# A change to a kernel

A Trainium2 kernel in Tile for eight cores. Each change is traced through the code before it is run; then its result is given, and at the end why.

## The inputs

From the reference program:

~~~python
kernel_name = 'mk_early_fusion_d1_tok_img1024_r4_79979d'
~~~

The reference program's inputs, by name, type and shape, before any split over the cores:

~~~text
x: bfloat16 [16, 3, 96, 96]
txt: bfloat16 [16, 77, 256]
L0_tok_W: bfloat16 [768, 256]
L0_tok_b: bfloat16 [256]
L0_tok_cls_token: bfloat16 [1, 1, 256]
L0_tok_pos_embedding: bfloat16 [1, 37, 256]
L0_tok_gamma: bfloat16 [256]
L0_tok_beta: bfloat16 [256]
L0_attn_W_dq: bfloat16 [128, 256]
L0_attn_W_uq: bfloat16 [256, 128]
L0_attn_W_dkv: bfloat16 [128, 256]
L0_attn_W_uk: bfloat16 [256, 128]
L0_attn_W_uv: bfloat16 [256, 128]
L0_attn_W_o: bfloat16 [256, 256]
L0_ffn_w_gate: bfloat16 [1024, 256]
L0_ffn_w_up: bfloat16 [1024, 256]
L0_ffn_w_down: bfloat16 [256, 1024]
~~~

## The kernel

This version passes the check below.

~~~python
from contextlib import ExitStack
import ml_dtypes
import numpy as np
import concourse.bass as bass
import concourse.tile as tile
from concourse import mybir
F32 = mybir.dt.float32
BF = mybir.dt.bfloat16
HF = mybir.dt.float16
ALU = mybir.AluOpType
ACT = mybir.ActivationFunctionType
AX = mybir.AxisListType
T = 114
E = 256
NH = 16
MAGIC = 1536.0
GROUPS = [list(range(8))]
CORE8 = ("core_a", "core_b", "hbm")
def input_shard_spec():
    return {
        "x": (CORE8, None, None, None),
        "txt": (CORE8, None, None),
        "L0_ffn_w_gate": (CORE8, None),
        "L0_ffn_w_up": (CORE8, None),
        "L0_ffn_w_down": (None, CORE8),
    }
NC_ = 128 + 5 * T
def _positions():
    p0 = np.arange(T)
    p1 = p0.copy()
    p1[:64] = np.arange(64) + 37
    p1[64:101] = np.arange(37)
    return p0, p1
def _consts():
    c = np.zeros((128, NC_), np.float32)
    c[:, :128] = np.eye(128)
    for b, pos in enumerate(_positions()):
        ok = pos[None, :] <= pos[:, None]
        m = np.where(ok, 0.0, -1e30)
        o = 128 + T + 2 * T * b
        c[:T, o : o + T] = m
        c[:T, o + T : o + 2 * T] = m.T
    o = 128
    for i in range(36):
        for r in (1 + i, 65 + i):
            c[i + 1, o + r] = 1
            c[37, o + r] = 1
    for r in (0, 64):
        c[0, o + r] = 1
        c[38, o + r] = 1
    return c.astype(ml_dtypes.bfloat16)
def kernel(tc, ins, outs):
    nc = tc.nc
    out = outs[0]
    W = ins["L0_tok_W"]
    cst_dram = nc.inline_tensor(_consts(), name="cst")
    ET = mybir.EngineType
    with (
        ExitStack() as stack,
        tc.sbuf_pool(name="sb", bufs=1) as sb,
        tc.psum_pool(name="pa", bufs=1) as pa,
        tc.psum_pool(name="pb", bufs=2) as pb,
    ):
        S = [pa.tile([128, 512], F32, name="S%d" % i) for i in range(4)]
        def psq(name):
            return pb.tile([128, 512], F32, name=name, tag="q")
        def psg(name):
            return pb.tile([128, 512], F32, name=name, tag="g")
        def st_(shape, dt, name):
            return sb.tile(shape, dt, name=name)
        def mm(out, lhsT, rhs, start=True, stop=True):
            nc.tensor.matmul(out, lhsT, rhs, start=start, stop=stop, skip_group_check=True)
        manual = stack.enter_context(ExitStack())
        manual.enter_context(tc.manual_schedule(engines={ET.PE, ET.Activation, ET.DVE, ET.Pool}))
        warm = st_([128, 512], BF, "warm")
        nc.vector.memset(warm[:], 0.0)
        xr = st_([72, 768], BF, "xr")
        nc.sync.dma_start(out=xr[:], in_=ins["x"].rearrange("b c (r p) w -> (b c r) (p w)", p=8))
        cst = st_([128, NC_], BF, "cst")
        nc.scalar.dma_start(out=cst[:, 0 : 128 + T], in_=cst_dram[:, 0 : 128 + T])
        wt = st_([128, 6, E], BF, "wt")
        Wv = W.rearrange("(n q) e -> q n e", q=128)
        nc.sync.dma_start(out=wt[:, 0:3, :], in_=Wv[:, 0:3, :])
        nc.sync.dma_start(out=wt[:, 3:6, :], in_=Wv[:, 3:6, :])
        pbc = st_([39, E], BF, "pbc")
        nc.scalar.dma_start(out=pbc[0:37, :], in_=ins["L0_tok_pos_embedding"][0, :, :])
        nc.gpsimd.dma_start(out=pbc[37:38, :], in_=ins["L0_tok_b"][:].unsqueeze(0))
        nc.gpsimd.dma_start(out=pbc[38:39, :], in_=ins["L0_tok_cls_token"][0, :, :])
        gam = st_([T, E], BF, "gam")
        nc.gpsimd.dma_start(out=gam[:], in_=ins["L0_tok_gamma"][:].partition_broadcast(T))
        tx = st_([T, 2, E], BF, "tx")
        beta = ins["L0_tok_beta"][:]
        txt = ins["txt"]
        fw = st_([128, 3, E], BF, "fw")
        nc.gpsimd.dma_start(out=tx[0:37, 0, :], in_=beta.partition_broadcast(37))
        nc.gpsimd.dma_start(out=fw[:, 0, :], in_=ins["L0_ffn_w_gate"][:, :])
        nc.gpsimd.dma_start(out=tx[64:101, 1, :], in_=beta.partition_broadcast(37))
        nc.gpsimd.dma_start(out=fw[:, 1, :], in_=ins["L0_ffn_w_up"][:, :])
        nc.gpsimd.dma_start(
            out=fw[:, 2, :].rearrange("p (a i) -> p a i", a=2),
            in_=ins["L0_ffn_w_down"].rearrange("(a p) i -> p a i", p=128),
        )
        wuq = st_([128, 2, 128], BF, "wuq")
        nc.sync.dma_start(out=wuq[:], in_=ins["L0_attn_W_uq"].rearrange("(a p) l -> p a l", p=128))
        wdq = st_([128, E], BF, "wdq")
        nc.sync.dma_start(out=wdq[:], in_=ins["L0_attn_W_dq"][:, :])
        nc.scalar.dma_start(out=tx[37:T, 0, :], in_=txt[0, :, :])
        nc.scalar.dma_start(out=tx[0:64, 1, :], in_=txt[1, 0:64, :])
        nc.sync.dma_start(out=tx[101:T, 1, :], in_=txt[1, 64:77, :])
        wuk = st_([128, 2, 128], BF, "wuk")
        nc.sync.dma_start(out=wuk[:], in_=ins["L0_attn_W_uk"].rearrange("(a p) l -> p a l", p=128))
        wdkv = st_([128, E], BF, "wdkv")
        nc.sync.dma_start(out=wdkv[:], in_=ins["L0_attn_W_dkv"][:, :])
        wo = st_([128, 2, E], BF, "wo")
        nc.sync.dma_start(out=wo[:], in_=ins["L0_attn_W_o"].rearrange("(a p) j -> p a j", p=128))
        nc.sync.dma_start(out=cst[:, 128 + T :], in_=cst_dram[:, 128 + T :])
        wuv = st_([128, 2, 128], BF, "wuv")
        nc.gpsimd.dma_start(out=wuv[:], in_=ins["L0_attn_W_uv"].rearrange("(a p) l -> p a l", p=128))
        nc.scalar.preload_act_table_set("natural_log_exp_and_others")
        ident = cst[:, 0:128]
        sel = cst[0:39, 128 : 128 + T]
        o = 128 + T
        maskq = [cst[0:T, o + 2 * T * b : o + 2 * T * b + T] for b in range(2)]
        maskt = [cst[0:T, o + 2 * T * b + T : o + 2 * T * b + 2 * T] for b in range(2)]
        eps = st_([128, 1], F32, "eps")
        nc.vector.memset(eps[:], 1e-5)
        neghalf = st_([128, 1], F32, "neghalf")
        nc.vector.memset(neghalf[:], -0.5)
        onesf = st_([128, 128], F32, "onesf")
        nc.vector.memset(onesf[:], 1.0)
        mq = st_([128, 2, NH, 32], HF, "mq")
        mk = st_([128, 2, NH, 32], HF, "mk")
        xT = st_([128, 12, 37], BF, "xT")
        nc.vector.memset(xT[:, :, 0:1], 0.0)
        nc.vector.memset(mq[:], 0.0)
        nc.vector.memset(mk[:], 0.0)
        negm = [st_([T, NH, 32], BF, "negm%d" % b) for b in range(2)]
        va = [st_([T, NH, 17], HF, "va%d" % b) for b in range(2)]
        for b in range(2):
            nc.vector.memset(negm[b][:], 0.0)
            nc.vector.memset(va[b][:, :, 16:17], 1.0)
        tall = st_([128, 8, 3], F32, "tall")
        wall = [st_([128, 8, E], BF, "wall%d" % t) for t in range(3)]
        oall = [st_([T, 8, n], BF, "oall%d" % i) for i, n in enumerate((E, E))]
        cc = stack.enter_context(
            tc.collective(replica_groups=GROUPS, shared_outs=[t[:] for t in (tall, *wall, *oall)], sems=6)
        )
        fill = psq("fill")
        def fillers(n, cols=512):
            for _ in range(n):
                mm(fill[:, 0:cols], warm[:, 0:128], warm[:, 0:cols])
        fillers(5)
        xr2 = st_([72, 6, 8, 16], BF, "xr2")
        nc.vector.tensor_copy(out=xr2[:], in_=xr[:].rearrange("q (p v s) -> q v p s", p=8, v=6))
        for v in range(6):
            mm(
                S[v // 3][:, 72 * (v % 3) : 72 * (v % 3) + 72], xr2[:, v].rearrange("q p s -> q (p s)"),
                ident[0:72, 0:72].rearrange("p (r h) -> p h r", h=2),
            )
        fillers(1)
        for k in range(2):
            nc.vector.tensor_copy(
                out=xT[:, :, 1:].rearrange("p q (r v) -> p q r v", v=6)[:, :, :, 3 * k : 3 * k + 3],
                in_=S[k][:, 0:216].rearrange("p (v q r) -> p q r v", v=3, r=6),
            )
        mm(S[2][0:T, 0:E], sel, pbc[:], True, False)
        for n in range(6):
            c, hf = n // 2, n % 2
            for b in range(2):
                mm(
                    S[2][64 * b : 64 * b + 37, 0:E], xT[:, 6 * hf + 3 * b + c, :],
                    wt[:, n, :], False, n == 5,
                )
        bsel = st_([T, 2], F32, "bsel")
        for b in range(2):
            nc.vector.tensor_reduce(
                out=bsel[:, b : b + 1], in_=ident[0:T, 64 * b : 64 * b + 37], axis=AX.X, op=ALU.add
            )
        nc.vector.tensor_scalar(
            out=bsel[:], in0=bsel[:], scalar1=1e4, scalar2=1e4, op0=ALU.mult, op1=ALU.subtract
        )
        kone = st_([128, 1], F32, "kone")
        nc.vector.tensor_reduce(
            out=kone[:], in_=ident.rearrange("p (i r) -> p i r", r=32)[:, :, 16:17], axis=AX.XY, op=ALU.add
        )
        identh = st_([128, 128], HF, "identh")
        nc.vector.tensor_copy(out=identh[:], in_=ident)
        part = st_([128, 3], F32, "part")
        def absum(i):
            nc.vector.tensor_reduce(
                out=part[:, i : i + 1], in_=fw[:, i, :], axis=AX.X, op=ALU.add, apply_absolute_value=True
            )
        absum(0)
        wuqT = st_([128, E], BF, "wuqT")
        pu_ = psg("pu_")
        for a in range(2):
            mm(pu_[:, 128 * a : 128 * a + 128], wuq[:, a, :], ident)
        nc.scalar.copy(out=wuqT[:], in_=pu_[:, 0:E])
        fillers(1)
        pB = psg("pB")
        mqT = st_([128, 2, E], HF, "mqT")
        for jb in range(2):
            mm(pB[:, 256 * jb : 256 * jb + 256], wuqT[:, 128 * jb : 128 * jb + 128], wdq[:])
        pA = psg("pA")
        for cb in range(2):
            mm(pA[:, 256 * cb : 256 * cb + 256], wdq[:, 128 * cb : 128 * cb + 128], wuqT[:])
        wT = st_([128, 3, E], BF, "wT")
        pfw = psq("pfw")
        pws = [pfw]
        def fw_t(i):
            for a in range(2):
                mm(
                    pws[i // 2][:, 256 * (i % 2) + 128 * a : 256 * (i % 2) + 128 * a + 128],
                    fw[:, i, 128 * a : 128 * a + 128], ident,
                )
        fillers(1)
        fw_t(0)
        fw_t(1)
        fillers(1)
        h = st_([T, 2, E], F32, "h")
        st0 = st_([T, 6], F32, "st0")
        nc.vector.bn_stats(out=st0[:], in_=S[2][0:T, 0:E])
        mv0 = st_([T, 2], F32, "mv0")
        nc.vector.bn_aggr(out=mv0[:], in_=st0[:])
        t0 = st_([T, E], F32, "t0")
        nc.vector.scalar_tensor_tensor(
            out=t0[:], in0=S[2][0:T, 0:E], scalar=mv0[:, 0:1], in1=gam[:], op0=ALU.subtract, op1=ALU.mult
        )
        rb = st_([T, 2], F32, "rb")
        ln0 = st_([T, 1], F32, "ln0")
        nc.scalar.activation(out=ln0[:], in_=mv0[:, 1:2], func=ACT.Ln, bias=eps[0:T, :])
        for b in range(2):
            nc.scalar.activation(
                out=rb[:, b : b + 1], in_=ln0[:], func=ACT.Exp, scale=-0.5, bias=bsel[:, b : b + 1]
            )
        nc.scalar.copy(out=mqT[:].rearrange("p k e -> p (k e)"), in_=pB[:])
        x1 = [st_([T, E], HF, "x1%d" % b) for b in range(2)]
        m1 = [st_([T, 2], F32, "m1%d" % b) for b in range(2)]
        s1 = [st_([T, 6], F32, "s1%d" % b) for b in range(2)]
        r1, ln1 = [None, None], [None, None]
        x1T = [st_([128, 2, T], HF, "x1T%d" % b) for b in range(2)]
        def blend(b):
            nc.vector.scalar_tensor_tensor(
                out=h[:, b, :], in0=t0[:], scalar=rb[:, b : b + 1], in1=tx[:, b, :], op0=ALU.mult, op1=ALU.add
            )
        def stats(b):
            nc.vector.bn_stats(out=s1[b][:], in_=h[:, b, :])
            nc.vector.bn_aggr(out=m1[b][:], in_=s1[b][:])
        def rstd1(b):
            ln1[b] = st_([T, 1], F32, "ln1%d" % b)
            r1[b] = st_([T, 1], F32, "r1%d" % b)
            nc.scalar.activation(out=ln1[b][:], in_=m1[b][:, 1:2], func=ACT.Ln, bias=eps[0:T, :])
        def rstd1_exp(b):
            nc.scalar.activation(out=r1[b][:], in_=ln1[b][:], func=ACT.Exp, scale=-0.5)
        def normed(b):
            nc.vector.tensor_scalar(
                out=x1[b][:], in0=h[:, b, :], scalar1=m1[b][:, 0:1], scalar2=r1[b][:], op0=ALU.subtract, op1=ALU.mult
            )
        def x1t(b):
            px = S[0] if b == 0 else psg("px1")
            for a in range(2):
                mm(px[:, a * T : a * T + T], x1[b][:, 128 * a : 128 * a + 128], identh[0:T, 0:T])
            return px
        def x1_evac(b, px):
            eng = (nc.vector.tensor_copy, nc.scalar.copy)[b]
            eng(out=x1T[b][:].rearrange("p a t -> p (a t)"), in_=px[:, 0 : 2 * T])
        woT = st_([128, 2, E], BF, "woT")
        keffT = st_([128, E], HF, "keffT")
        for jb in range(2):
            mm(S[3][:, 0:E], wuk[:, jb, :], mqT[:, jb, :], jb == 0, jb == 1)
        fillers(1)
        blend(0)
        stats(0)
        rstd1(0)
        rstd1_exp(0)
        nc.scalar.copy(out=keffT[:], in_=S[3][:, 0:E])
        nc.scalar.mul(out=mq[:, :, :, 0:16], in_=pA[:].rearrange("p (k h d) -> p k h d", k=2, d=16), mul=0.25)
        absum(1)
        absum(2)
        def mask(i, m):
            mm(S[i][0:T, 0 : 4 * T], ident[0:T, 0:T], m.unsqueeze(1).to_broadcast([T, 4, T]), True, False)
        mask(1, maskq[0])
        mask(2, maskq[0])
        normed(0)
        px0 = x1t(0)
        pD = psg("pD")
        for cb in range(2):
            mm(pD[:, 256 * cb : 256 * cb + 256], wdkv[:, 128 * cb : 128 * cb + 128], keffT[:])
        nc.scalar.copy(out=mk[:, :, :, 0:16], in_=pD[:].rearrange("p (k h d) -> p k h d", k=2, d=16))
        blend(1)
        x1_evac(0, px0)
        qT = [st_([128, 4 * T], HF, "qT%d" % b) for b in range(2)]
        q2 = [st_([128, 4 * T], HF, "q2%d" % b) for b in range(2)]
        kT = [st_([128, 4 * T], HF, "kT%d" % b) for b in range(2)]
        pq = [psq("pq%d" % b) for b in range(2)]
        pks = [None, None]
        def qk(b):
            pk = psg("pk%d" % b)
            for m, p in ((mq, pq[b]), (mk, pk)):
                for c in range(4):
                    for kc in range(2):
                        mm(
                            p[:, c * T : c * T + T], m[:, kc, 4 * c : 4 * c + 4, :].rearrange("p h d -> p (h d)"),
                            x1T[b][:, kc, :], c == 0 and kc == 0, kc == 1,
                        )
            nc.scalar.copy(out=qT[b][:], in_=pq[b][:, 0 : 4 * T])
            pks[b] = pk
        def qk_evac(b):
            o, i = kT[b][:], pks[b][:, 0 : 4 * T]
            if b == 0:
                nc.vector.tensor_scalar(out=o, in0=i, scalar1=kone[:], scalar2=None, op0=ALU.add)
            else:
                nc.scalar.activation(out=o, in_=i, func=ACT.Identity, bias=kone[:])
        def vv(b):
            pv = psg("pv%d" % b)
            for kc in range(2):
                mm(pv[0:T, 0:E], x1T[b][:, kc, :], mv[:, kc, :], kc == 0, kc == 1)
            return pv
        def va_evac(b, pv):
            nc.vector.tensor_copy(
                out=va[b][:, :, 0:16], in_=pv[0:T, 0:E].rearrange("p (h d) -> p h d", d=16)
            )
        def scores(ii, lhs, rhs):
            for c in range(4):
                ct = slice(c * T, c * T + T)
                for i in ii:
                    r = slice(32 * i, 32 * i + 32)
                    mm(S[i][0:T, ct], lhs[r, ct], rhs[r, ct], False, c == 3)
        def row_max(b, i):
            nc.vector.tensor_reduce(
                out=negm[b][:].rearrange("p (c i) r -> p c i r", i=4)[:, :, i, 16],
                in_=S[i][0:T, 0 : 4 * T].rearrange("p (c k) -> p c k", c=4),
                axis=AX.X, op=ALU.max, negate=True,
            )
        def sub_max(b):
            for c in range(4):
                mm(
                    pq[b][:, c * T : c * T + T], negm[b][:, 4 * c : 4 * c + 4, :].rearrange("p h r -> p (h r)"),
                    ident[0:T, 0:T], False, True,
                )
            (nc.scalar.copy, nc.vector.tensor_copy)[b](out=q2[b][:], in_=pq[b][:, 0 : 4 * T])
        ex = [st_([T, 4, 4 * T], BF, "ex%d" % b) for b in range(2)]
        py = [None, None]
        def expo(b, i):
            nc.scalar.activation(out=ex[b][:, i, :], in_=S[i][0:T, 0 : 4 * T], func=ACT.Exp)
        def pvmm(b, ii):
            for i in ii:
                for c in range(4):
                    hh = 4 * c + i
                    mm(py[b][0:T, 17 * hh : 17 * hh + 17], ex[b][:, i, c * T : c * T + T], va[b][:, hh, :])
        qk(0)
        stats(1)
        qk_evac(0)
        rstd1(1)
        rstd1_exp(1)
        for i in (3, 0):
            mask(i, maskq[0])
        pm = psg("pm")
        pws.append(pm)
        mm(pm[:, 256:259], onesf[:], part[:])
        fw_t(2)
        tot = st_([128, 3], F32, "tot")
        nc.scalar.copy(out=tot[:], in_=pm[:, 256:259])
        inc = cc.remote_dma_broadcast_einops(tall[:], tot[:], remote_sem=cc.sems[0], repeat="R p f -> S p R f")
        cc.wait_inc(cc.sems[0], inc, acquire=[tall[:]])
        nc.scalar.copy(out=wT[:, 2, :], in_=pm[:, 0:E])
        normed(1)
        nc.scalar.copy(out=wT[:, 0:2, :], in_=pfw[:].rearrange("p (i e) -> p i e", i=2))
        scores(range(4), qT[0], kT[0])
        px1 = x1t(1)
        x1_evac(1, px1)
        pwo = psg("pwo")
        for kc in range(2):
            for a in range(2):
                mm(
                    pwo[:, 256 * kc + 128 * a : 256 * kc + 128 * a + 128],
                    wo[:, a, 128 * kc : 128 * kc + 128], ident,
                )
        nc.scalar.copy(out=woT[:].rearrange("p k e -> p (k e)"), in_=pwo[:])
        row_max(0, 0)
        row_max(0, 1)
        wmean = st_([128, 3], F32, "wmean")
        nc.vector.tensor_reduce(out=wmean[:], in_=tall[:].rearrange("p r f -> p f r"), axis=AX.X, op=ALU.add)
        row_max(0, 2)
        nc.vector.tensor_scalar(
            out=wmean[:], in0=wmean[:], scalar1=1.0 / (1024 * 256), scalar2=1e-5, op0=ALU.mult, op1=ALU.max
        )
        row_max(0, 3)
        thr = st_([128, 2, 3], F32, "thr")
        for k in range(2):
            nc.vector.tensor_scalar(
                out=thr[:, k, :], in0=wmean[:], scalar1=0.5 - k, scalar2=None, op0=ALU.mult
            )
        sgn = st_([128, 2, 3, E], BF, "sgn")
        tern = [st_([128, E], BF, "tern%d" % t) for t in range(3)]
        def ternary(eng, i):
            for k in range(2):
                eng.tensor_scalar(
                    out=sgn[:, k, i, :], in0=wT[:, i, :], scalar1=thr[:, k, i : i + 1], scalar2=None,
                    op0=(ALU.is_gt, ALU.is_lt)[k],
                )
            eng.tensor_tensor(out=tern[i][:], in0=sgn[:, 0, i, :], in1=sgn[:, 1, i, :], op=ALU.subtract)
        def share(i):
            inc = cc.remote_dma_broadcast_einops(
                wall[i][:], tern[i][:], remote_sem=cc.sems[1 + i], repeat="R p f -> S p R f"
            )
            cc.wait_inc(cc.sems[1 + i], inc, acquire=[wall[i][:]])
        ternary(nc.gpsimd, 1)
        share(1)
        ternary(nc.gpsimd, 2)
        veff = st_([128, E], HF, "veff")
        mv = st_([128, 2, E], HF, "mv")
        qk(1)
        qk_evac(1)
        for i in (0, 1):
            mask(i, maskq[1])
        pF = psg("pF")
        for jb in range(2):
            mm(pF[:, 0:E], wuv[:, jb, :], woT[:, jb, :], jb == 0, jb == 1)
        nc.scalar.copy(out=veff[:], in_=pF[:, 0:E])
        scores((0, 1), qT[1], kT[1])
        row_max(1, 0)
        row_max(1, 1)
        sub_max(0)
        mask(2, maskq[1])
        mask(3, maskq[1])
        scores((2, 3), qT[1], kT[1])
        pE = psg("pE")
        for cb in range(2):
            mm(pE[:, 256 * cb : 256 * cb + 256], wdkv[:, 128 * cb : 128 * cb + 128], veff[:])
        nc.scalar.copy(out=mv[:].rearrange("p k e -> p (k e)"), in_=pE[:])
        row_max(1, 2)
        row_max(1, 3)
        mask(0, maskt[0])
        mask(1, maskt[0])
        scores((0, 1), kT[0], q2[0])
        expo(0, 0)
        expo(0, 1)
        mask(2, maskt[0])
        sub_max(1)
        mask(3, maskt[0])
        scores((2, 3), kT[0], q2[0])
        pvs = [vv(0), vv(1)]
        va_evac(0, pvs[0])
        va_evac(1, pvs[1])
        expo(0, 2)
        expo(0, 3)
        ternary(nc.vector, 0)
        share(0)
        share(2)
        for i in (0, 1):
            mask(i, maskt[1])
        scores((0, 1), kT[1], q2[1])
        expo(1, 0)
        expo(1, 1)
        py[0] = psg("py0")
        pvmm(0, (0,))
        for i in (2, 3):
            mask(i, maskt[1])
        scores((2, 3), kT[1], q2[1])
        expo(1, 2)
        expo(1, 3)
        pvmm(0, (1, 2, 3))
        py[1] = psg("py1")
        nc.scalar.preload_act_table(ACT.Silu)
        pvmm(1, range(4))
        fill2 = psq("fill2")
        h1 = [st_([T, E], F32, "h1%d" % b) for b in range(2)]
        obuf = st_([T, 2, E], BF, "obuf")
        xqT = [st_([128, 2, T], BF, "xqT%d" % b) for b in range(2)]
        sg = [st_([T, 3], F32, "sg%d" % b) for b in range(2)]
        sl = [st_([T, 2, 512], F32, "sl%d" % b) for b in range(2)]
        z = [st_([T, 2, 512], F32, "z%d" % b) for b in range(2)]
        zq = [st_([T, 2, 512], HF, "zq%d" % b) for b in range(2)]
        zT = [st_([128, 8, T], BF, "zT%d" % b) for b in range(2)]
        def small(n, name):
            return st_([T, n], F32, name)
        xqs = [None, None]
        pyv, rs, s2, m2, r2, d, am, qs, qr, sx, ama, rc, qz, sz, sd, pzs = ([None, None] for _ in range(16))
        def alloc(b):
            n = "%d" % b
            pyv[b] = py[b][0:T, 0 : 17 * NH].rearrange("p (h d) -> p h d", d=17)
            rs[b] = small(NH, "rs" + n)
            s2[b], m2[b] = small(6, "s2" + n), small(2, "m2" + n)
            for one, w, nm in (
                (r2, 1, "r2"), (am, 1, "am"), (qs, 1, "qs"), (qr, 1, "qr"), (sx, 1, "sx"), (ama, 2, "ama"),
                (rc, 2, "rc"), (qz, 1, "qz"), (sz, 1, "sz"), (sd, 1, "sd"), (d, E, "d"),
            ):
                one[b] = small(w, nm + n)
            xqs[b] = st_([T, E], HF, "xq" + n)
        def head_sum(b):
            nc.vector.reciprocal(out=rs[b][:], in_=pyv[b][:, :, 16])
        def head_norm(b):
            nc.vector.tensor_tensor(
                out=h1[b][:].rearrange("p (h d) -> p h d", d=16), in0=pyv[b][:, :, 0:16],
                in1=rs[b][:].unsqueeze(2).to_broadcast([T, NH, 16]), op=ALU.mult,
            )
        def resid2(b):
            nc.vector.tensor_add(out=h1[b][:], in0=h1[b][:], in1=h[:, b, :])
        def stats2(b):
            nc.vector.bn_stats(out=s2[b][:], in_=h1[b][:])
        def aggr2(b):
            nc.vector.bn_aggr(out=m2[b][:], in_=s2[b][:])
            nc.gpsimd.tensor_scalar(
                out=r2[b][:], in0=m2[b][:, 1:2], scalar1=1e-5, scalar2=1e-10, op0=ALU.add, op1=ALU.mult
            )
            nc.gpsimd.tensor_tensor(out=r2[b][:], in0=r2[b][:], in1=neghalf[0:T], op=ALU.pow)
        def center2(b):
            nc.vector.tensor_scalar(
                out=d[b][:], in0=h1[b][:], scalar1=m2[b][:, 0:1], scalar2=None, op0=ALU.subtract
            )
        def amax2(b):
            nc.vector.tensor_reduce(out=am[b][:], in_=d[b][:], axis=AX.X, op=ALU.max, apply_absolute_value=True)
        def quant2(b):
            nc.vector.reciprocal(out=qs[b][:], in_=am[b][:])
            nc.vector.tensor_scalar(
                out=qr[b][:], in0=qs[b][:], scalar1=r2[b][:], scalar2=127.0, op0=ALU.min, op1=ALU.mult
            )
            nc.vector.tensor_scalar(
                out=xqs[b][:], in0=d[b][:], scalar1=qr[b][:], scalar2=MAGIC, op0=ALU.mult, op1=ALU.add
            )
            nc.gpsimd.tensor_scalar(
                out=sx[b][:], in0=am[b][:], scalar1=r2[b][:], scalar2=1.0, op0=ALU.mult, op1=ALU.max
            )
            nc.gpsimd.tensor_scalar(
                out=sg[b][:], in0=wmean[0:T, :], scalar1=sx[b][:], scalar2=1e-5 / 127.0, op0=ALU.mult, op1=ALU.mult
            )
        pxq = [None, None]
        def xq_t(b):
            pxq[b] = psg("pxq%d" % b)
            for a in range(2):
                mm(pxq[b][:, a * T : a * T + T], xqs[b][:, 128 * a : 128 * a + 128], identh[0:T, 0:T])
        def xq_evac(b):
            nc.scalar.activation(
                out=xqT[b][:].rearrange("p a t -> p (a t)"), in_=pxq[b][:, 0 : 2 * T], func=ACT.Copy, bias=-MAGIC
            )
        def gate_up(b, hf):
            for t in range(2):
                for kc in range(2):
                    mm(
                        S[2 * hf + t][0:T, :], xqT[b][:, kc, :],
                        wall[t][:, 4 * hf : 4 * hf + 4, 128 * kc : 128 * kc + 128], kc == 0, kc == 1,
                    )
            nc.scalar.activation(
                out=sl[b][:, hf, :], in_=S[2 * hf][0:T, :], func=ACT.Silu, scale=sg[b][:, 0:1]
            )
        def zmul(b, hf):
            nc.vector.scalar_tensor_tensor(
                out=z[b][:, hf, :], in0=S[2 * hf + 1][0:T, :], scalar=sg[b][:, 1:2], in1=sl[b][:, hf, :],
                op0=ALU.mult, op1=ALU.mult,
            )
        def zmax(b, hf):
            nc.vector.tensor_reduce(
                out=ama[b][:, hf : hf + 1], in_=z[b][:, hf, :], axis=AX.X, op=ALU.max, apply_absolute_value=True
            )
        def zrec(b, hf):
            nc.vector.reciprocal(out=rc[b][:, hf : hf + 1], in_=ama[b][:, hf : hf + 1])
        def zclip(b):
            nc.vector.tensor_scalar(out=rc[b][:, 0:1], in0=rc[b][:, 0:1], scalar1=1e5, scalar2=None, op0=ALU.min)
        def zscale(b):
            nc.vector.tensor_scalar(
                out=qz[b][:], in0=rc[b][:, 1:2], scalar1=rc[b][:, 0:1], scalar2=127.0, op0=ALU.min, op1=ALU.mult
            )
            nc.gpsimd.tensor_scalar(
                out=sz[b][:], in0=ama[b][:, 1:2], scalar1=ama[b][:, 0:1], scalar2=1e-5, op0=ALU.max, op1=ALU.max
            )
            nc.gpsimd.tensor_scalar(
                out=sd[b][:], in0=sz[b][:], scalar1=wmean[0:T, 2:3], scalar2=1.0 / 127.0, op0=ALU.mult, op1=ALU.mult
            )
        def zquant(b):
            zv, zo = (t[b][:].rearrange("p h f -> p (h f)") for t in (z, zq))
            nc.vector.tensor_scalar(
                out=zo[:, 0:640], in0=zv[:, 0:640], scalar1=qz[b][:], scalar2=MAGIC, op0=ALU.mult, op1=ALU.add
            )
            nc.scalar.activation(
                out=zo[:, 640:1024], in_=zv[:, 640:1024], func=ACT.Copy, scale=qz[b][:], bias=MAGIC
            )
        def zq_t(b):
            pzs[b] = [psq("pz%d%d" % (b, hf)) for hf in range(2)]
            for hf in range(2):
                for a in range(4):
                    mm(pzs[b][hf][:, a * T : a * T + T], zq[b][:, hf, 128 * a : 128 * a + 128], identh[0:T, 0:T])
        def z_evac(b, hf):
            o = zT[b][:, 4 * hf : 4 * hf + 4, :].rearrange("p a t -> p (a t)")
            i = pzs[b][hf][:, 0 : 4 * T]
            if b == 1 and hf == 1:
                nc.vector.tensor_scalar(out=o, in0=i, scalar1=-MAGIC, scalar2=None, op0=ALU.add)
            else:
                nc.scalar.activation(out=o, in_=i, func=ACT.Copy, bias=-MAGIC)
        pd = [None, None]
        def down(b, cols=slice(0, E)):
            pd[b] = psg("pd%d" % b)
            n = cols.stop - cols.start
            for a in range(8):
                mm(pd[b][0:T, 0:n], zT[b][:, a, :], wall[2][:, a, cols], a == 0, a == 7)
        def result(b, cols):
            nc.vector.scalar_tensor_tensor(
                out=obuf[:, b, cols], in0=pd[b][0:T, 0 : cols.stop - cols.start], scalar=sd[b][:],
                in1=h1[b][:, cols], op0=ALU.mult, op1=ALU.add,
            )
        def send(b, sem, cols):
            return cc.remote_dma_broadcast_einops(
                oall[b][:, :, cols], obuf[:, b, cols], remote_sem=sem, repeat="R p f -> S p R f"
            )
        def store(b):
            oo = out.rearrange("(r b) t e -> b t r e", b=2)[b]
            if b == 0:
                nc.sync.dma_start(out=oo, in_=oall[b][:])
            else:
                nc.sync.dma_start(out=oo[37:101], in_=oall[b][0:64])
                nc.scalar.dma_start(out=oo[0:37], in_=oall[b][64:101])
                nc.sync.dma_start(out=oo[101:T], in_=oall[b][101:T])
        def fillers2(n):
            for _ in range(n):
                mm(fill2[:], warm[:, 0:128], warm[:])
        alloc(0)
        alloc(1)
        head_sum(0)
        head_norm(0)
        resid2(0)
        stats2(0)
        head_sum(1)
        aggr2(0)
        center2(0)
        head_norm(1)
        amax2(0)
        resid2(1)
        quant2(0)
        fillers2(6)
        xq_t(0)
        fillers2(2)
        stats2(1)
        xq_evac(0)
        gate_up(0, 0)
        gate_up(0, 1)
        aggr2(1)
        center2(1)
        amax2(1)
        quant2(1)
        xq_t(1)
        xq_evac(1)
        zmul(0, 0)
        gate_up(1, 0)
        zmul(0, 1)
        gate_up(1, 1)
        zmax(0, 0)
        zrec(0, 0)
        zmax(0, 1)
        zclip(0)
        zrec(0, 1)
        zmul(1, 0)
        zscale(0)
        zquant(0)
        zmul(1, 1)
        fillers2(2)
        zq_t(0)
        z_evac(0, 0)
        z_evac(0, 1)
        zmax(1, 0)
        zrec(1, 0)
        zmax(1, 1)
        zclip(1)
        zrec(1, 1)
        down(0)
        zscale(1)
        zquant(1)
        result(0, slice(0, E))
        inc = send(0, cc.sems[4], slice(0, E))
        cc.wait_inc(cc.sems[4], inc, acquire=[oall[0][:]])
        store(0)
        zq_t(1)
        z_evac(1, 0)
        z_evac(1, 1)
        halves = [slice(0, 128), slice(128, 256)]
        inc = 0
        for cols in halves:
            down(1, cols)
            result(1, cols)
            inc += send(1, cc.sems[5], cols)
        cc.wait_inc(cc.sems[5], inc, acquire=[oall[1][:]])
        store(1)
~~~

## The check

Each version is built for the chip and then run in the instruction-level simulator with its race detector on. The run must end, and the outputs must be finite and agree with the reference within bounds. A version can fail by a data race, a semaphore race, a deadlock, NaN or inf, wrong values, a read of memory that it has not written, or a refusal by the build. The simulator fills memory that was never written with NaN and refuses most reads of bytes that still belong to an earlier tile. Tile gives a tile its slot at its first write; tiles of one tag take their slots in the order in which the code first writes them, while other ready work may be reordered; a deadlock over slots is found when the kernel is built.

## Change 1, to the kernel above

~~~diff
--- before.py
+++ after.py
@@ -39,7 +39,7 @@
         m = np.where(ok, 0.0, -1e30)
         o = 128 + T + 2 * T * b
         c[:T, o : o + T] = m
-        c[:T, o + T : o + 2 * T] = m.T
+        c[:T, o + T : o + 2 * T] = np.where(ok.T, 1e30, 0.0)
     o = 128
     for i in range(36):
         for r in (1 + i, 65 + i):
@@ -59,13 +59,10 @@
         ExitStack() as stack,
         tc.sbuf_pool(name="sb", bufs=1) as sb,
         tc.psum_pool(name="pa", bufs=1) as pa,
-        tc.psum_pool(name="pb", bufs=2) as pb,
     ):
         S = [pa.tile([128, 512], F32, name="S%d" % i) for i in range(4)]
-        def psq(name):
-            return pb.tile([128, 512], F32, name=name, tag="q")
-        def psg(name):
-            return pb.tile([128, 512], F32, name=name, tag="g")
+        Q = [pa.tile([128, 512], F32, name="Q%d" % i) for i in range(2)]
+        G = [pa.tile([128, 512], F32, name="G%d" % i) for i in range(2)]
         def st_(shape, dt, name):
             return sb.tile(shape, dt, name=name)
         def mm(out, lhsT, rhs, start=True, stop=True):
@@ -121,7 +118,7 @@
         sel = cst[0:39, 128 : 128 + T]
         o = 128 + T
         maskq = [cst[0:T, o + 2 * T * b : o + 2 * T * b + T] for b in range(2)]
-        maskt = [cst[0:T, o + 2 * T * b + T : o + 2 * T * b + 2 * T] for b in range(2)]
+        keep = [cst[0:T, o + 2 * T * b + T : o + 2 * T * b + 2 * T] for b in range(2)]
         eps = st_([128, 1], F32, "eps")
         nc.vector.memset(eps[:], 1e-5)
         neghalf = st_([128, 1], F32, "neghalf")
@@ -145,7 +142,7 @@
         cc = stack.enter_context(
             tc.collective(replica_groups=GROUPS, shared_outs=[t[:] for t in (tall, *wall, *oall)], sems=6)
         )
-        fill = psq("fill")
+        fill = Q[0]
         def fillers(n, cols=512):
             for _ in range(n):
                 mm(fill[:, 0:cols], warm[:, 0:128], warm[:, 0:cols])
@@ -192,25 +189,24 @@
             )
         absum(0)
         wuqT = st_([128, E], BF, "wuqT")
-        pu_ = psg("pu_")
+        pu_ = G[0]
         for a in range(2):
             mm(pu_[:, 128 * a : 128 * a + 128], wuq[:, a, :], ident)
         nc.scalar.copy(out=wuqT[:], in_=pu_[:, 0:E])
         fillers(1)
-        pB = psg("pB")
+        pB = G[1]
         mqT = st_([128, 2, E], HF, "mqT")
         for jb in range(2):
             mm(pB[:, 256 * jb : 256 * jb + 256], wuqT[:, 128 * jb : 128 * jb + 128], wdq[:])
-        pA = psg("pA")
+        pA = G[0]
         for cb in range(2):
             mm(pA[:, 256 * cb : 256 * cb + 256], wdq[:, 128 * cb : 128 * cb + 128], wuqT[:])
         wT = st_([128, 3, E], BF, "wT")
-        pfw = psq("pfw")
-        pws = [pfw]
+        pfw = Q[1]
         def fw_t(i):
             for a in range(2):
                 mm(
-                    pws[i // 2][:, 256 * (i % 2) + 128 * a : 256 * (i % 2) + 128 * a + 128],
+                    pfw[:, 256 * (i % 2) + 128 * a : 256 * (i % 2) + 128 * a + 128],
                     fw[:, i, 128 * a : 128 * a + 128], ident,
                 )
         fillers(1)
@@ -257,7 +253,7 @@
                 out=x1[b][:], in0=h[:, b, :], scalar1=m1[b][:, 0:1], scalar2=r1[b][:], op0=ALU.subtract, op1=ALU.mult
             )
         def x1t(b):
-            px = S[0] if b == 0 else psg("px1")
+            px = (S[0], G[1])[b]
             for a in range(2):
                 mm(px[:, a * T : a * T + T], x1[b][:, 128 * a : 128 * a + 128], identh[0:T, 0:T])
             return px
@@ -283,49 +279,49 @@
         mask(2, maskq[0])
         normed(0)
         px0 = x1t(0)
-        pD = psg("pD")
+        pD = G[1]
         for cb in range(2):
             mm(pD[:, 256 * cb : 256 * cb + 256], wdkv[:, 128 * cb : 128 * cb + 128], keffT[:])
+        mm(S[3][:, 0:3], onesf[:], part[:])
+        tot = st_([128, 3], F32, "tot")
+        nc.scalar.copy(out=tot[:], in_=S[3][:, 0:3])
+        inc = cc.remote_dma_broadcast_einops(tall[:], tot[:], remote_sem=cc.sems[0], repeat="R p f -> S p R f")
+        cc.wait_inc(cc.sems[0], inc, acquire=[tall[:]])
         nc.scalar.copy(out=mk[:, :, :, 0:16], in_=pD[:].rearrange("p (k h d) -> p k h d", k=2, d=16))
         blend(1)
         x1_evac(0, px0)
         qT = [st_([128, 4 * T], HF, "qT%d" % b) for b in range(2)]
         q2 = [st_([128, 4 * T], HF, "q2%d" % b) for b in range(2)]
         kT = [st_([128, 4 * T], HF, "kT%d" % b) for b in range(2)]
-        pq = [psq("pq%d" % b) for b in range(2)]
-        pks = [None, None]
-        def qk(b):
-            pk = psg("pk%d" % b)
-            for m, p in ((mq, pq[b]), (mk, pk)):
-                for c in range(4):
-                    for kc in range(2):
-                        mm(
-                            p[:, c * T : c * T + T], m[:, kc, 4 * c : 4 * c + 4, :].rearrange("p h d -> p (h d)"),
-                            x1T[b][:, kc, :], c == 0 and kc == 0, kc == 1,
-                        )
+        pq, pk = Q, G
+        def project(b, m, p):
+            for c in range(4):
+                for kc in range(2):
+                    mm(
+                        p[:, c * T : c * T + T], m[:, kc, 4 * c : 4 * c + 4, :].rearrange("p h d -> p (h d)"),
+                        x1T[b][:, kc, :], c == 0 and kc == 0, kc == 1,
+                    )
+        def q_evac(b):
             nc.scalar.copy(out=qT[b][:], in_=pq[b][:, 0 : 4 * T])
-            pks[b] = pk
-        def qk_evac(b):
-            o, i = kT[b][:], pks[b][:, 0 : 4 * T]
+        def k_evac(b):
+            o, i = kT[b][:], pk[b][:, 0 : 4 * T]
             if b == 0:
                 nc.vector.tensor_scalar(out=o, in0=i, scalar1=kone[:], scalar2=None, op0=ALU.add)
             else:
                 nc.scalar.activation(out=o, in_=i, func=ACT.Identity, bias=kone[:])
         def vv(b):
-            pv = psg("pv%d" % b)
             for kc in range(2):
-                mm(pv[0:T, 0:E], x1T[b][:, kc, :], mv[:, kc, :], kc == 0, kc == 1)
-            return pv
-        def va_evac(b, pv):
+                mm(G[b][0:T, 0:E], x1T[b][:, kc, :], mv[:, kc, :], kc == 0, kc == 1)
+        def va_evac(b):
             nc.vector.tensor_copy(
-                out=va[b][:, :, 0:16], in_=pv[0:T, 0:E].rearrange("p (h d) -> p h d", d=16)
-            )
-        def scores(ii, lhs, rhs):
+                out=va[b][:, :, 0:16], in_=G[b][0:T, 0:E].rearrange("p (h d) -> p h d", d=16)
+            )
+        def scores(banks, lhs, rhs, masked=False):
             for c in range(4):
                 ct = slice(c * T, c * T + T)
-                for i in ii:
+                for i, bank in banks:
                     r = slice(32 * i, 32 * i + 32)
-                    mm(S[i][0:T, ct], lhs[r, ct], rhs[r, ct], False, c == 3)
+                    mm(bank[0:T, ct], lhs[r, ct], rhs[r, ct], not masked and c == 0, c == 3)
         def row_max(b, i):
             nc.vector.tensor_reduce(
                 out=negm[b][:].rearrange("p (c i) r -> p c i r", i=4)[:, :, i, 16],
@@ -340,57 +336,57 @@
                 )
             (nc.scalar.copy, nc.vector.tensor_copy)[b](out=q2[b][:], in_=pq[b][:, 0 : 4 * T])
         ex = [st_([T, 4, 4 * T], BF, "ex%d" % b) for b in range(2)]
-        py = [None, None]
-        def expo(b, i):
-            nc.scalar.activation(out=ex[b][:, i, :], in_=S[i][0:T, 0 : 4 * T], func=ACT.Exp)
+        em = [st_([T, 4, 4 * T], BF, "em%d" % b) for b in range(2)]
+        py = G
+        def expo(b, i, bank):
+            nc.scalar.activation(out=ex[b][:, i, :], in_=bank[0:T, 0 : 4 * T], func=ACT.Exp)
+        def keep_causal(b, i):
+            nc.vector.tensor_tensor(
+                out=em[b][:, i, :].rearrange("p (c q) -> p c q", c=4),
+                in0=ex[b][:, i, :].rearrange("p (c q) -> p c q", c=4),
+                in1=keep[b].unsqueeze(1).to_broadcast([T, 4, T]), op=ALU.min,
+            )
         def pvmm(b, ii):
             for i in ii:
                 for c in range(4):
                     hh = 4 * c + i
-                    mm(py[b][0:T, 17 * hh : 17 * hh + 17], ex[b][:, i, c * T : c * T + T], va[b][:, hh, :])
-        qk(0)
+                    mm(py[b][0:T, 17 * hh : 17 * hh + 17], em[b][:, i, c * T : c * T + T], va[b][:, hh, :])
+        project(0, mq, pq[0])
+        q_evac(0)
+        project(0, mk, pk[0])
         stats(1)
-        qk_evac(0)
+        nc.vector.tensor_copy(out=wT[:, 0:2, :], in_=pfw[:].rearrange("p (i e) -> p i e", i=2))
+        k_evac(0)
         rstd1(1)
         rstd1_exp(1)
-        for i in (3, 0):
-            mask(i, maskq[0])
-        pm = psg("pm")
-        pws.append(pm)
-        mm(pm[:, 256:259], onesf[:], part[:])
-        fw_t(2)
-        tot = st_([128, 3], F32, "tot")
-        nc.scalar.copy(out=tot[:], in_=pm[:, 256:259])
-        inc = cc.remote_dma_broadcast_einops(tall[:], tot[:], remote_sem=cc.sems[0], repeat="R p f -> S p R f")
-        cc.wait_inc(cc.sems[0], inc, acquire=[tall[:]])
-        nc.scalar.copy(out=wT[:, 2, :], in_=pm[:, 0:E])
+        mask(3, maskq[0])
+        mask(0, maskq[0])
+        wmean = st_([128, 3], F32, "wmean")
+        nc.vector.tensor_reduce(out=wmean[:], in_=tall[:].rearrange("p r f -> p f r"), axis=AX.X, op=ALU.add)
         normed(1)
-        nc.scalar.copy(out=wT[:, 0:2, :], in_=pfw[:].rearrange("p (i e) -> p i e", i=2))
-        scores(range(4), qT[0], kT[0])
+        nc.vector.tensor_scalar(
+            out=wmean[:], in0=wmean[:], scalar1=1.0 / (1024 * 256), scalar2=1e-5, op0=ALU.mult, op1=ALU.max
+        )
+        scores([(i, S[i]) for i in range(4)], qT[0], kT[0], True)
         px1 = x1t(1)
         x1_evac(1, px1)
-        pwo = psg("pwo")
+        for a in range(2):
+            mm(Q[1][:, 128 * a : 128 * a + 128], fw[:, 2, 128 * a : 128 * a + 128], ident)
+        nc.scalar.copy(out=wT[:, 2, :], in_=Q[1][:, 0:E])
         for kc in range(2):
             for a in range(2):
                 mm(
-                    pwo[:, 256 * kc + 128 * a : 256 * kc + 128 * a + 128],
+                    G[0][:, 256 * kc + 128 * a : 256 * kc + 128 * a + 128],
                     wo[:, a, 128 * kc : 128 * kc + 128], ident,
                 )
-        nc.scalar.copy(out=woT[:].rearrange("p k e -> p (k e)"), in_=pwo[:])
         row_max(0, 0)
-        row_max(0, 1)
-        wmean = st_([128, 3], F32, "wmean")
-        nc.vector.tensor_reduce(out=wmean[:], in_=tall[:].rearrange("p r f -> p f r"), axis=AX.X, op=ALU.add)
-        row_max(0, 2)
-        nc.vector.tensor_scalar(
-            out=wmean[:], in0=wmean[:], scalar1=1.0 / (1024 * 256), scalar2=1e-5, op0=ALU.mult, op1=ALU.max
-        )
-        row_max(0, 3)
         thr = st_([128, 2, 3], F32, "thr")
         for k in range(2):
             nc.vector.tensor_scalar(
                 out=thr[:, k, :], in0=wmean[:], scalar1=0.5 - k, scalar2=None, op0=ALU.mult
             )
+        for i in range(1, 4):
+            row_max(0, i)
         sgn = st_([128, 2, 3, E], BF, "sgn")
         tern = [st_([128, E], BF, "tern%d" % t) for t in range(3)]
         def ternary(eng, i):
@@ -405,66 +401,59 @@
                 wall[i][:], tern[i][:], remote_sem=cc.sems[1 + i], repeat="R p f -> S p R f"
             )
             cc.wait_inc(cc.sems[1 + i], inc, acquire=[wall[i][:]])
-        ternary(nc.gpsimd, 1)
-        share(1)
-        ternary(nc.gpsimd, 2)
+        for i in range(3):
+            ternary(nc.gpsimd, i)
+            share(i)
+        project(1, mq, pq[1])
+        q_evac(1)
+        project(1, mk, pk[1])
+        k_evac(1)
+        nc.scalar.copy(out=woT[:].rearrange("p k e -> p (k e)"), in_=G[0][:])
+        for i in (0, 1):
+            mask(i, maskq[1])
         veff = st_([128, E], HF, "veff")
         mv = st_([128, 2, E], HF, "mv")
-        qk(1)
-        qk_evac(1)
-        for i in (0, 1):
-            mask(i, maskq[1])
-        pF = psg("pF")
-        for jb in range(2):
-            mm(pF[:, 0:E], wuv[:, jb, :], woT[:, jb, :], jb == 0, jb == 1)
-        nc.scalar.copy(out=veff[:], in_=pF[:, 0:E])
-        scores((0, 1), qT[1], kT[1])
+        scores([(i, S[i]) for i in (0, 1)], qT[1], kT[1], True)
         row_max(1, 0)
         row_max(1, 1)
+        for jb in range(2):
+            mm(G[0][:, 0:E], wuv[:, jb, :], woT[:, jb, :], jb == 0, jb == 1)
+        nc.scalar.copy(out=veff[:], in_=G[0][:, 0:E])
         sub_max(0)
-        mask(2, maskq[1])
-        mask(3, maskq[1])
-        scores((2, 3), qT[1], kT[1])
-        pE = psg("pE")
-        for cb in range(2):
-            mm(pE[:, 256 * cb : 256 * cb + 256], wdkv[:, 128 * cb : 128 * cb + 128], veff[:])
-        nc.scalar.copy(out=mv[:].rearrange("p k e -> p (k e)"), in_=pE[:])
+        for i in (2, 3):
+            mask(i, maskq[1])
+        scores([(i, S[i]) for i in (2, 3)], qT[1], kT[1], True)
         row_max(1, 2)
         row_max(1, 3)
-        mask(0, maskt[0])
-        mask(1, maskt[0])
-        scores((0, 1), kT[0], q2[0])
-        expo(0, 0)
-        expo(0, 1)
-        mask(2, maskt[0])
+        for cb in range(2):
+            mm(G[1][:, 256 * cb : 256 * cb + 256], wdkv[:, 128 * cb : 128 * cb + 128], veff[:])
+        nc.scalar.copy(out=mv[:].rearrange("p k e -> p (k e)"), in_=G[1][:])
+        scores([(0, S[0]), (1, S[1])], kT[0], q2[0])
+        expo(0, 0, S[0])
+        expo(0, 1, S[1])
+        vv(0)
+        scores([(2, Q[0]), (3, S[2])], kT[0], q2[0])
+        expo(0, 2, Q[0])
+        expo(0, 3, S[2])
+        vv(1)
+        va_evac(0)
         sub_max(1)
-        mask(3, maskt[0])
-        scores((2, 3), kT[0], q2[0])
-        pvs = [vv(0), vv(1)]
-        va_evac(0, pvs[0])
-        va_evac(1, pvs[1])
-        expo(0, 2)
-        expo(0, 3)
-        ternary(nc.vector, 0)
-        share(0)
-        share(2)
-        for i in (0, 1):
-            mask(i, maskt[1])
-        scores((0, 1), kT[1], q2[1])
-        expo(1, 0)
-        expo(1, 1)
-        py[0] = psg("py0")
-        pvmm(0, (0,))
-        for i in (2, 3):
-            mask(i, maskt[1])
-        scores((2, 3), kT[1], q2[1])
-        expo(1, 2)
-        expo(1, 3)
-        pvmm(0, (1, 2, 3))
-        py[1] = psg("py1")
+        keep_causal(0, 0)
+        keep_causal(0, 1)
+        scores([(0, S[3]), (1, S[0])], kT[1], q2[1])
+        expo(1, 0, S[3])
+        expo(1, 1, S[0])
+        scores([(2, S[1]), (3, Q[0])], kT[1], q2[1])
+        expo(1, 2, S[1])
+        expo(1, 3, Q[0])
+        keep_causal(0, 2)
+        keep_causal(0, 3)
+        va_evac(1)
+        pvmm(0, range(4))
+        for i in range(4):
+            keep_causal(1, i)
         nc.scalar.preload_act_table(ACT.Silu)
         pvmm(1, range(4))
-        fill2 = psq("fill2")
         h1 = [st_([T, E], F32, "h1%d" % b) for b in range(2)]
         obuf = st_([T, 2, E], BF, "obuf")
         xqT = [st_([128, 2, T], BF, "xqT%d" % b) for b in range(2)]
@@ -527,7 +516,7 @@
             )
         pxq = [None, None]
         def xq_t(b):
-            pxq[b] = psg("pxq%d" % b)
+            pxq[b] = G[b]
             for a in range(2):
                 mm(pxq[b][:, a * T : a * T + T], xqs[b][:, 128 * a : 128 * a + 128], identh[0:T, 0:T])
         def xq_evac(b):
@@ -576,7 +565,7 @@
                 out=zo[:, 640:1024], in_=zv[:, 640:1024], func=ACT.Copy, scale=qz[b][:], bias=MAGIC
             )
         def zq_t(b):
-            pzs[b] = [psq("pz%d%d" % (b, hf)) for hf in range(2)]
+            pzs[b] = Q
             for hf in range(2):
                 for a in range(4):
                     mm(pzs[b][hf][:, a * T : a * T + T], zq[b][:, hf, 128 * a : 128 * a + 128], identh[0:T, 0:T])
@@ -589,7 +578,7 @@
                 nc.scalar.activation(out=o, in_=i, func=ACT.Copy, bias=-MAGIC)
         pd = [None, None]
         def down(b, cols=slice(0, E)):
-            pd[b] = psg("pd%d" % b)
+            pd[b] = G[b]
             n = cols.stop - cols.start
             for a in range(8):
                 mm(pd[b][0:T, 0:n], zT[b][:, a, :], wall[2][:, a, cols], a == 0, a == 7)
@@ -610,9 +599,9 @@
                 nc.sync.dma_start(out=oo[37:101], in_=oall[b][0:64])
                 nc.scalar.dma_start(out=oo[0:37], in_=oall[b][64:101])
                 nc.sync.dma_start(out=oo[101:T], in_=oall[b][101:T])
-        def fillers2(n):
+        def fillers2(n, bank):
             for _ in range(n):
-                mm(fill2[:], warm[:, 0:128], warm[:])
+                mm(bank[:], warm[:, 0:128], warm[:])
         alloc(0)
         alloc(1)
         head_sum(0)
@@ -626,9 +615,9 @@
         amax2(0)
         resid2(1)
         quant2(0)
-        fillers2(6)
+        fillers2(6, Q[1])
         xq_t(0)
-        fillers2(2)
+        fillers2(2, Q[1])
         stats2(1)
         xq_evac(0)
         gate_up(0, 0)
@@ -652,7 +641,7 @@
         zscale(0)
         zquant(0)
         zmul(1, 1)
-        fillers2(2)
+        fillers2(2, G[1])
         zq_t(0)
         z_evac(0, 0)
         z_evac(0, 1)
~~~

### Trace

1. The diff in order.
 - `_consts`: the second mask per batch becomes `np.where(ok.T, 1e30, 0.0)`.
 - Pool `pb` goes. `Q[0..1]` and `G[0..1]` join `S[0..3]` in `pa`.
 - `maskt` becomes `keep`. `fill`, `pu_`, `pB`, `pA`, `pfw`, `px1` and `pD` become fixed banks.
 - The `part` total moves to `S[3][:, 0:3]`, and its broadcast is issued earlier.
 - `qk` splits into `project`, `q_evac`, `k_evac`. `vv` writes `G[b]`. `scores` takes (row tile, bank) pairs and a `masked` flag.
 - `em` and `keep_causal` are new, and `pvmm` reads `em`.
 - `wT`, `wmean`, `ternary` and `share` move, with all three ternaries on GpSimd.
 - The second score pass uses `S`, `Q[0]` and `S[3]` without masks.
 - `pxq`, `pzs`, `pd` and `fillers2` use `G` and `Q`.

2. PSUM space. Each [128,512] fp32 tile is 2048 bytes per partition, which is one bank. 4 + 2 + 2 = 8 banks, and the Trainium skill's PSUM page gives eight per partition. `pb` held two tags of two, so the total is unchanged. SBUF grows by `em`, 2 × 4 × 456 × 2 = 7296 bytes, small beside what the tile list leaves free.

3. Life of `G[0]`, by code order: `pu_` (read into `wuqT`); `pA` (read into `mq`); k of batch 0 (read by `k_evac(0)`); `wo` transposes (read into `woT`); `wuv` product (read into `veff`); `vv(0)` (read by `va_evac(0)`); `pvmm(0)`; `xq_t(0)`; `down(0)`. Is any overwrite placed before a reader? The long hold is `wo`: between its matmuls and the `woT` copy stand `project(1, mq, pq[1])` and `project(1, mk, pk[1])`, which write `Q[1]` and `G[1]`. The next `G[0]` write, the `wuv` product, reads `woT`, so it follows the copy.

4. Life of `G[1]`: `pB` (to `mqT`), `pD` (to `mk`), `px1` (to `x1T[1]`), k of batch 1 (to `kT[1]`), `wdkv`×`veff` (to `mv`), `vv(1)` (to `va[1]`), `pvmm(1)`, `xq_t(1)`, fillers, `down(1)`. Each reader is written before the next writer. `fillers2(2, G[1])` comes after `xq_evac(1)`. `head_sum(1)` and `head_norm(1)`, the readers of the attention output, come before `xq_t(1)`. The second half of `down(1)` overwrites columns 0 to 127 after `result` of the first half. These are ordinary write-after-read pairs on one tile, which Tile synchronises.

5. Life of `Q`. `Q[0]`: fillers, q of batch 0, `sub_max(0)`, scores (0,2), scores (1,3), `zq_t`. `Q[1]`: `fw_t(0)`, `fw_t(1)`, the third weight, q of batch 1, `sub_max(1)`, fillers, `zq_t`. Question: is q still in the bank when `sub_max` adds to it with start False? For batch 0 nothing writes `Q[0]` from `project(0, mq, pq[0])` until `sub_max(0)`. For batch 1 the third weight goes to `Q[1]` before `project(1, mq, pq[1])`, and is read by `wT[:, 2, :]` first. Fillers on `Q[1]` come after `sub_max(1)` copied `q2[1]`. The bits hold too: `project` starts only at c == 0, kc == 0, so the 456 columns end with set bits and the addition accumulates.

6. Accumulation in `scores`. Masked pass: start is `not True and ...`, False, after `mask` opened the bank with start True over 4·114 = 456 columns. Unmasked pass, c = 0: start True clears the bank's bits over the quadrants of partitions 0–113, all four. At c = 1, 2, 3 start is False, the columns' bits are clear, and each overwrites its own 114 columns. Fresh values everywhere; stale sums from an earlier use cannot leak in.

7. Row tiles in one bank. Row slice 32i is a different row tile, and the skill's PSUM page says different row tiles must not write one bank at once. Inside each call, the pairs have distinct banks: (S0,S1), (Q0,S2), (S3,S0), (S1,Q0). Across calls, does a reader stand between? `S[2]` changes from tile 2 to tile 3 after `row_max(1, 2)`; `S[3]` from 3 to 0 after `row_max(1, 3)`; `S[0]` from 0 to 1 after `expo(0, 0)`; `S[1]` from 1 to 2 after `expo(0, 1)`; `Q[0]` from 2 to 3 after `expo(0, 2)`. Each write must wait on a reader that itself waited for the old matmuls.

8. Causality by value. `keep` is [k, q], 1e30 where position k ≤ position q, as in `m.T`. `min(ex, 1e30)` keeps a finite exponential; `min(ex, 0)` is 0 because ex is non-negative. The row maximum is still taken over allowed keys, so a forbidden score can exceed it and its exponential can exceed 1. Could it overflow? That needs a gap above about 88. The scores carry a 0.25 scale on normed input and pass through fp16 `q2` with the maximum inside, which would already be coarse at such sizes. Even an infinity is cut to 0 by the minimum before `pvmm`. The input scale is not printed, so a little doubt stays.

9. `keep_causal` legality: VectorE, two SBUF bf16 inputs starting at partition 0, step-0 broadcast on the middle dimension, bf16 output. `ex` is written by `expo` before it, `cst[:, 128 + T :]` by the sync DMA, and `em[b]` by four calls before `pvmm(b, range(4))`. For batch 1 the loop precedes `pvmm(1, ...)`.

10. The moved total. `S[3]` held `keffT` input, copied before. `part` has all three columns after `absum(1)`, `absum(2)`. `tot` is read from columns 0–2, then `mask(3, maskq[0])` writes after that copy. Each core sends before VectorE reads `tall` for `wmean`, and the send needs no later VectorE work, so waiting earlier forms no cycle. `sems[0]` keeps one send and one wait.

11. Ternaries. `wT[:, 0:2, :]` is now written by VectorE from `Q[1]`, `wT[:, 2, :]` by ScalarE, `thr` by VectorE, all in code before the GpSimd loop. GpSimd touches SBUF only. `share(i)` uses `sems[1 + i]`, once each, so no wait shares increments. Each share needs only its own ternary.

12. In-order queues. PE: `sub_max(1)` needs `row_max(1, 0..3)`, all earlier on VectorE, which need matmuls earlier on PE. VectorE: `va_evac(0)` needs `vv(0)`, earlier on PE than `sub_max(1)`; `keep_causal(0, 2)` needs `expo(0, 2)`, earlier on ScalarE than `expo(1, 0)`. `scores` into `Q[0]` for batch 1 waits on `expo(0, 2)`, also earlier. No circle closes. `mv` is bound before `vv(0)` is called.

13. Weighing. No place yields a certain or schedule-dependent fault. The riskiest new access is the reuse of `Q[0]` for scores while it served `sub_max(0)`; the line `out=q2[b][:], in_=pq[b][:, 0 : 4 * T]` stands before it, and the scores read `q2[0]` itself. What remains is the unprinted scale behind the unmasked exponentials. The forecast is a pass.

Verdict before the run: it passes the check (chance of passing: 86 in 100).

### Result

The version produced NaN or inf.

~~~text
concourse.bass_interp.WorkerFailure: Worker process crashed during simulation: 1 (exit code 1), 2 (exit code 1), 3 (exit code 1), 4 (exit code 1), 5 (exit code 1), 6 (exit code 1), 7 (exit code 1), 8 (exit code 1)
Worker 1 raised bass_rust.NonfiniteError: dt.float32@S0_100_set:[[512, 114], [1, 456]]_acted has 539 nonfinite elements, 1.0368574946137272%
(The other workers' errors are in this exception's `raised`, and on stderr.)
~~~

## Trying a fix

Worker 1's message puts 539 nonfinite elements in an activation result over the `S0` view of 114 x 456 = 51984, or 1.0369 percent. After the change `expo` applies `ACT.Exp` there to scores without `mask(i, maskt[b])`. `row_max` covers allowed keys only, so a forbidden score minus that maximum can exceed about 88, where fp32 exp overflows; query position 0, with one allowed key, is the likeliest place. Step 8 raised this but relied on `keep_causal`, which runs after the check on `Exp`. Calls `expo(0, 0, S[0])` and `expo(1, 1, S[0])` both fit the view. A repair must bound the exponent before `Exp` and leave allowed values alone. A ceiling of 60 inside `expo` does so for all eight calls; a maximum over all keys could underflow every allowed term.

~~~diff
--- before.py
+++ after.py
@@ -340,4 +340,7 @@
         py = G
         def expo(b, i, bank):
+            nc.vector.tensor_scalar(
+                out=bank[0:T, 0 : 4 * T], in0=bank[0:T, 0 : 4 * T], scalar1=60.0, scalar2=None, op0=ALU.min
+            )
             nc.scalar.activation(out=ex[b][:, i, :], in_=bank[0:T, 0 : 4 * T], func=ACT.Exp)
         def keep_causal(b, i):
~~~

Exp of at most 60 is about 1.1e26, finite in fp32 and bf16; `keep_causal` then cuts forbidden entries to 0. Allowed scores lie near or below 0, so they stay untouched. The eight added VectorE instructions rewrite fp32 PSUM in place, with matmuls before and `Exp` after in code order, so no circle of waits forms, and no memory is added. Later matmuls open each bank with start True. A second fault hidden behind this one is the main risk. Chance of passing: 88 in 100.

The patched version passed the check.

The run confirms that bounding the exponent cures the overflow: no inf forms, and the outputs agree with the reference; the patched version was not run on a chip. The ceiling of 60 was not tested call by call, nor does the run show which call overflowed. The patch keeps the whole change, and gives up only that ScalarE could read each bank straight after its matmuls: a VectorE pass now stands between. The patch mends no wrong output: `keep_causal` gives 0 for a forbidden pair with or without the ceiling. It only keeps the inf out of the intermediate result that the check inspects.

## Why change 1 failed

The rule that decides is the check's own: an inf in an activation result fails, even where later code discards it. Before the change, `mask(i, maskt[b])` put -1e30 under the forbidden pairs ahead of `ACT.Exp`, so they came out as 0.

On a chip only the checker objects: the minimum of inf and the mask's 0 is 0, allowed entries stay near or below 1, and `pvmm` reads only `em` (not run).

The trace in hindsight. Step 8 went wrong. It asked "Could it overflow?" and answered with "Even an infinity is cut to 0 by the minimum before `pvmm`". That is true of the value in `em`, but not enough for a check that also looks at `ex`.

It also assumed that a gap of 88 would make fp16 `q2` too coarse. fp16 spacing between 64 and 128 is 1/16, so such sizes are workable, and the patched version uses the same `q2`.

The printed choice of `np.where(ok.T, 1e30, 0.0)` with `ALU.min`, where a 0/1 factor would give NaN from inf × 0, hinted that the edit allowed for infinities. Step 13 then named the reuse of `Q[0]` as the riskiest access, although step 8 had left the larger doubt open.

To carry over. When a causal mask moves from before an exponential to after it, while the subtracted maximum covers only allowed keys, check whether the forbidden entries can overflow in the exponential itself. A later minimum that discards the inf does not satisfy a check on intermediates.
